# A change to a kernel

A Trainium2 kernel in raw Bass. Each change is traced through the code before it is run; then its result is given, and at the end why.

## The inputs

From the reference program:

~~~python
kernel_name = 'mk_macaron_d2_jaxref_r8_e0b0c8'
~~~

The reference program's inputs, by name, type and shape:

~~~text
L0_attn_x: float32 [4, 512, 128]
L0_attn_wq: float32 [128, 128]
L0_attn_wk: float32 [128, 128]
L0_attn_wv: float32 [128, 128]
L0_attn_out_w: float32 [128, 128]
L0_attn_out_b: float32 [128]
L0_ffn_q_node_w: float32 [15, 128]
L0_ffn_q_node_b: float32 [15]
L0_ffn_q_w1: float32 [16, 128, 64]
L0_ffn_q_b1: float32 [16, 64]
L0_ffn_q_w2: float32 [16, 64, 128]
L0_ffn_q_b2: float32 [16, 128]
L0_ffn_k_node_w: float32 [15, 128]
L0_ffn_k_node_b: float32 [15]
L0_ffn_k_w1: float32 [16, 128, 64]
L0_ffn_k_b1: float32 [16, 64]
L0_ffn_k_w2: float32 [16, 64, 128]
L0_ffn_k_b2: float32 [16, 128]
L0_ffn_v_node_w: float32 [15, 128]
L0_ffn_v_node_b: float32 [15]
L0_ffn_v_w1: float32 [16, 128, 64]
L0_ffn_v_b1: float32 [16, 64]
L0_ffn_v_w2: float32 [16, 64, 128]
L0_ffn_v_b2: float32 [16, 128]
L1_attn_norm_w: float32 [128]
L1_attn_W_in: float32 [128, 512]
L1_attn_conv_w: float32 [256, 4]
L1_attn_conv_b: float32 [256]
L1_attn_W_x: float32 [256, 96]
L1_attn_W_dt: float32 [64, 256]
L1_attn_b_dt: float32 [256]
L1_attn_A_log: float32 [256, 16]
L1_attn_D: float32 [256]
L1_attn_W_out: float32 [256, 128]
L1_ffn_gate_w: float32 [8, 128]
L1_ffn_gate_bias: float32 [8]
L1_ffn_w1: float32 [8, 256, 128]
L1_ffn_w2: float32 [8, 128, 256]
L1_ffn_w3: float32 [8, 256, 128]
L1_ffn_sw1: float32 [256, 128]
L1_ffn_sw2: float32 [128, 256]
L1_ffn_sw3: float32 [256, 128]
~~~

## The kernel

This version passes the check below. Parts that the changes do not touch are left out, as marked.

~~~python
from contextlib import ExitStack
import numpy as np
import concourse.bass as bass
from concourse import mybir
F32 = mybir.dt.float32
F32R = mybir.dt.float32r
BF16 = mybir.dt.bfloat16
ALU = mybir.AluOpType
ACT = mybir.ActivationFunctionType
AX_X = mybir.AxisListType.X
P = 128
T = 512
NT = T // P
BATCHES = 4
PAIRS = BATCHES // 2
LEAVES, LEAF_W, TREES = 16, 64, 3
M1 = LEAVES * LEAF_W // P
STEPS = TREES * M1
EXPERTS, MLPS = 8, 9
MSTEPS = MLPS * 2
HEADS, DH, SLOTS = 16, 8, 6
NSTATE, NHALF = 16, 2
EPS = 1e-5
LEAF_SCALE = float(np.float32(1.0) / np.sqrt(P).astype(np.float32))
HEAD_SCALE = float(1.0 / np.sqrt(np.float32(DH)))
LAYERS = ["ffn", "mha", "ffn", "moe", "mamba", "moe"]
UNITS = [(kind, batch) for kind in LAYERS for batch in range(2)]
COUNT = {kind: sum(1 for u in UNITS if u[0] == kind) for kind in LAYERS}
COUNT["unit"], COUNT["pair"] = len(UNITS), 1
PART_RUNS = [(0, 3, 0), (3, 2, 1), (5, 1, 2)]
QUADS = HEADS // 4
SLOTS_4 = [(0, 0, 4)] + [(qt, h, n) for qt, n in ((1, 2), (2, 1), (3, 1)) for h in range(0, 4, n)]
NS1 = len(SLOTS_4)
STEPS_4 = 2 * NT
NS2 = QUADS * STEPS_4
def heads_plan():
    early, rate = NS1 + 11, 1.5
    jobs = [("slot", n) for n in range(QUADS * NS1)]
    for quad in range(QUADS):
        jobs.insert((quad + 1) * NS1 + quad + 2, ("turn", quad))
    plan = {-1: jobs[:early]}
    for step in range(NS2):
        at = [int(early + rate * (step + n)) for n in range(2)]
        plan[step] = jobs[at[0]:at[1]]
        if step % STEPS_4 == 5 and step > STEPS_4:
            plan[step].append(("rows", step // STEPS_4 - 1))
    plan[NS2] = [("rows", QUADS - 1)]
    return plan
HEADS_PLAN = heads_plan()
RING_OF_4 = len(HEADS_PLAN[-1]) - 8
HEADS_JOBS = [job for step in sorted(HEADS_PLAN) for job in HEADS_PLAN[step]]
DVE_STAGES = {0: "stats", 2: "rows", 4: "rms", 6: "low", 8: "first", 10: "second", 12: "third",
              14: "fourth", 15: "ranks", 16: "combine", 17: "row"}
POOL_STAGES = {0: "guess", 3: "rms", 8: "exp 0", 9: "exp 1", 10: "exp 2", 11: "exp 3"}
ACT_STAGES = {5: "high", 8: "exp 0"}
PE_STAGES = {4: "turn", 7: "first", 9: "second", 11: "third", 13: "fourth", 18: "weights"}
HEAD_DVE_STAGES = {0: "stats", 2: "rows", 6: "low", 7: "first", 9: "second", 10: "third", 11: "fourth", 12: "k first",
                   14: "k second", 15: "k rest", 16: "k last"}
HEAD_ACT_STAGES = {5: "high", 10: "q 0", 11: "q 1", 12: "q 2", 15: "k 0", 16: "k 1", 17: "k 2"}
HEAD_PE_STAGES = {4: "turn", 7: "first", 9: "second", 12: "k first", 14: "k second"}
FFN_LAG = 7
SPLIT_AT = (0, list(range(8, 24, 2))[:EXPERTS])
MOE_LAG = 2
ATTEND_AT = {0: [("values", 0)], 1: [("score", 2), ("turn", 1)], 3: [("turn", 2), ("score", 3)],
             5: [("weigh", 0), ("weigh", 1), ("weigh", 2), ("turn", 3)], 7: [("weigh", 3)]}
EXPS = [f"exp {t}" for t in range(NT)]
HEAD_PARTS = [f"{side} {c}" for side in "qk" for c in range(3)]
HEAD_ROTATIONS = ["first", "second", "k first", "k second"]
HEAD_RESIDUALS = ["third", "fourth", "k rest", "k last"]
HEAD_LAG = 11
def stage_at(table, i, kind):
    late = ("turn", "high", "low")
    if kind == "mha" and table is not POOL_STAGES:
        for own, ahead in ((DVE_STAGES, HEAD_DVE_STAGES), (ACT_STAGES, HEAD_ACT_STAGES), (PE_STAGES, HEAD_PE_STAGES)):
            if table is own:
                return ahead.get(i)
    if kind == "mamba":
        kept = late + ("stats", "rows", "rms", "guess")
        table = {n + 2 * (name in late): name for n, name in table.items() if name in kept}
    return table.get(i)
MAX_ROW = SLOTS * DH
class Signal:
    def __init__(self, sem, kind, per, step=1):
        self.sem, self.kind, self.per, self.step = sem, kind, per, step
        self.made = 0
    def by(self, instruction):
        self.made += 1
        instruction.then_inc(self.sem, self.step)
    def at(self, k, i):
        assert 0 <= k * self.per + i and i < self.per and k < COUNT[self.kind]
        return (k * self.per + i + 1) * self.step
    def whole(self):
        assert self.made == self.per * COUNT[self.kind], (self.made, self.per, self.kind)
def program(nc, A, out):
    with ExitStack() as ctx:
        def sb(name, shape, dt=F32, stack=ctx):
            return stack.enter_context(nc.sbuf_tensor(name, shape, dt))
        def sem(name):
            return ctx.enter_context(nc.semaphore(name))
        bank = ctx.enter_context(nc.psum_tensor("bank", [P, 8, T], F32))
# ... lines 101 to 127 left out
        identb, mask_qk, mask_kq = cbf[:, 0, :], cbf[:, 1, :], cbf[:, 2, :]
        tree = sb("tree", [96, TREES, P], BF16)
        pick = sb("pick", [96, 32], BF16)
        X = sb("X", [P, 2, NT, P])
        xn = sb("xn", [P, 2, NT, P])
        xT = [sb(f"xT_{s}", [P, 2, T], F32R) for s in "hl"]
        R = sb("R", [P, 2, TREES, T], BF16)
# ... lines 135 to 157 left out
        ROUTED = EXPERTS * MW1
# ... lines 159 to 176 left out
        s.close()
        s = ExitStack()
        m_sl = sb("m_sl", [P, 2, T], F32, s)
        m_t = sb("m_t", [P, 2, T], F32, s)
        m_h = sb("m_h", [P, 3, T], F32, s)
        m_yT = sb("m_yT", [P, T], F32, s)
        s.close()
        s = ExitStack()
        a_q = sb("a_q", [P, HEADS // 2, T], BF16, s)
        a_k = sb("a_k", [P, HEADS, T], BF16, s)
        a_v = sb("a_v", [P, NT, HEADS, 32], F32, s)
        a_p = sb("a_p", [P, 4, 2, T], F32, s)
        rope = sb("rope", [P, 2, T], F32, s)
        a_o = sb("a_o", [P, T], F32, s)
        a_mx = sb("a_mx", [P, QUADS, NT, 4], F32, s)
        a_mr = sb("a_mr", [P, NT, 4], F32, s)
        a_mp = sb("a_mp", [P, QUADS, NT, 3, 4], BF16, s)
        a_rec = sb("a_rec", [P, NT, 4], F32, s)
        s.close()
# ... lines 196 to 198 left out
        def a_rot(p):
            return [xn[:, b].rearrange("p t d -> p (t d)") for b in (p, 1 - p)]
# ... lines 201 to 218 left out
        stack_dram = nc.dram_tensor("stack_dram", [2, 2, P // 2, HEADS // 2, T], BF16, kind="Internal").ap()
        max_dram = nc.dram_tensor("max_dram", [QUADS, 12, T], BF16, kind="Internal").ap()
        signals = []
        def sig(name, kind, per, step=1):
            signals.append(Signal(sem(name), kind, per, step))
            return signals[-1]
# ... lines 225 to 272 left out
        f_pv = sig("f_pv", "ffn", NT)
        w_in = [sig(f"w_in_{n}", "pair", EXPERTS // 2, 16) for n in range(2)]
        w_hi = sig("w_hi", "pair", EXPERTS)
        w_lo = sig("w_lo", "pair", EXPERTS)
        m_a = sig("m_a", "moe", MSTEPS)
        m_b = sig("m_b", "moe", MSTEPS)
# ... lines 279 to 283 left out
        m_y = sig("m_y", "moe", 1)
        m_ytr = sig("m_ytr", "moe", 1)
        m_res = sig("m_res", "moe", 1)
        a_proj = sig("a_proj", "mha", 4)
        a_took = sig("a_took", "mha", 4)
        a_vpr = sig("a_vpr", "mha", 1)
        a_rotd = sig("a_rotd", "mha", 2)
        a_prt = sig("a_prt", "mha", 6)
        a_res = sig("a_res", "mha", 4)
        a_fill = sig("a_fill", "pair", 3)
        a_vok = sig("a_vok", "mha", 1)
        a_wr = sig("a_wr", "mha", 12, 16)
        a_ldq = [sig(f"a_ldq_{n}", "mha", 1, 16) for n in range(2)]
        a_ldk = [sig(f"a_ldk_{n}", "mha", 2, 16) for n in range(2)]
        a_rld = sig("a_rld", "pair", 1, 16)
        a_s1 = sig("a_s1", "mha", QUADS * NS1)
        a_m1 = sig("a_m1", "mha", QUADS * NS1)
        a_mpt = sig("a_mpt", "mha", QUADS)
        a_mtr = sig("a_mtr", "mha", QUADS)
        a_mok = sig("a_mok", "mha", QUADS)
        a_mwr = sig("a_mwr", "mha", QUADS, 16)
        a_mld = [sig(f"a_mld_{n}", "mha", 2, 16) for n in range(QUADS)]
        a_s2 = sig("a_s2", "mha", NS2)
# ... lines 307 to 346 left out
        NU = len(UNITS)
        def runs_on(u):
            return UNITS[u] in (("ffn", 0), ("moe", 0))
        def done_before(u):
            return 4 * sum(not runs_on(v) for v in range(u))
        def unit_end(eng, j, u):
            if runs_on(u):
                return
            eng.drain().then_inc(unit_done, 1)
            if u < NU - 1:
                eng.wait_ge(unit_done, done_before(u + 1))
            else:
                eng.wait_ge(pair_done, j + 1)
        def drive(m):
            return bank[:, (1, 6)[m], :]
        def job_bank(i):
            return (4, 5, 2, 3)[i % 4] if i < RING_OF_4 else 4 + i % 2
        def flat(ap):
            return ap.rearrange("p a b -> p (a b)")
        numbers = [x.num for x in (unit_done, x_in, x_out, x_next, dve_step)] + [x.sem.num for x in signals]
        assert numbers == list(range(unit_done.num, unit_done.num + len(numbers)))
        block = ctx.enter_context(nc.Block())
        NSMALL = 18
        @block.sync
        def _(sp):
            def load(dst, name, signal, part=slice(None)):
                sp.dma_start(dst, A[name][:, part] if name == "mw" else A[name]).then_inc(arrived[signal], 16)
# ... lines 374 to 386 left out
            for side, name in enumerate(("q_rows", "k_rows")):
                for odd in range(2):
                    sp.dma_start(stack_dram[side, odd, MAX_ROW:], A[name][:, odd]).then_inc(rows_in, 16)
            sp.wait_ge(rows_in, 64)
            with sp.Fori(0, PAIRS) as j:
# ... lines 392 to 397 left out
                for u, (kind, p) in enumerate(UNITS):
                    k = kth[u]
                    if kind == "mha":
                        if k % 2 == 0:
                            sp.wait_ge(unit_done, done_before(u))
                        else:
                            sp.wait_ge(a_s2.sem, a_s2.at(k - 1, NS2 - 1))
                        sp.wait_ge(a_wr.sem, a_wr.at(k, 11))
                        for n in range(2):
                            pairs = slice(4 * n, 4 * n + 4)
                            a_ldq[n].by(sp.dma_start(a_q[:, pairs], stack_dram[0].rearrange("o r h t -> (o r) h t")[:, pairs]))
                            for odd in range(2):
                                a_ldk[n].by(sp.dma_start(a_k[64 * odd:64 * odd + 64, 8 * n + odd:8 * n + 8:2],
                                                         stack_dram[1, odd][:, pairs]))
                        for quad in range(QUADS):
                            sp.wait_ge(a_mok.sem, a_mok.at(k, quad))
                            a_mwr.by(sp.dma_start(max_dram[quad], a_mT))
                            sp.wait_ge(a_mwr.sem, a_mwr.at(k, quad))
                            for odd in range(2):
                                r = 64 * odd + MAX_ROW
                                a_mld[quad].by(sp.dma_start(a_q[r:r + 3, 2 * quad:2 * quad + 2],
                                                      max_dram[quad].rearrange("(c h o) t -> o c h t", c=3, o=2)[odd]))
                    if u + 1 < NU and UNITS[u + 1][0] == "mha":
                        k = kth[u + 1]
# ... lines 422 to 424 left out
                        for side in range(2):
                            sp.wait_ge(a_prt.sem, a_prt.at(k, 3 * side + 2))
                            for slot, n, part in PART_RUNS:
                                for odd in range(2):
                                    src = a_parts[64 * odd:64 * odd + 64]
                                    src = src[:, part:part + 1].to_broadcast([64, n, T]) if side == 0 else src[:, 0:n]
                                    dst = stack_dram[side, odd, DH * slot:DH * (slot + n)]
                                    a_wr.by(sp.dma_start(dst.rearrange("(c d) h t -> (d h) c t", c=n), src))
                    if u == NU - 1:
                        sp.wait_ge(m_res.sem, m_res.at(k - 1, 0))
# ... lines 435 to 446 left out
        def _(pool):
            pool.memset(half[:], -0.5)
            pool.memset(euler[:], float(np.exp(np.float32(1.0))))
            pool.memset(cparts[:], 0.0)
            pool.wait_ge(arrived["small_in"], 16 * NSMALL)
            for c in range(4):
                nc.gpsimd.tensor_scalar(taps[:, c, :], ident[:], conv_w[:, 1, c:c + 1], None, ALU.mult) \
                    .then_inc(taps_done, 1)
                pool.wait_ge(taps_done, c + 1)
            pool.drain().then_inc(setup_done, 1)
            pool.wait_ge(setup_done, 3)
            def prologue(u, stage):
                if u == NU:
                    return
                kind, p = UNITS[u]
                k = kth[u]
                if stage == "guess":
                    pool.wait_ge(g_var.sem, g_var.at(u, 0))
                    g_rsq.by(nc.gpsimd.tensor_tensor(y0, ve, half[:, :, 0], ALU.pow))
                if stage == "rms" and kind == "mamba":
                    pool.wait_ge(r_var.sem, r_var.at(k, 0))
                    r_rsq.by(nc.gpsimd.tensor_tensor(y0, ve, half[:, :, 0], ALU.pow))
                if stage in EXPS and kind == "moe" and UNITS[u - 1][0] == "moe":
                    t = EXPS.index(stage)
                    pool.wait_ge(e_sub.sem, e_sub.at(k, 0))
                    e_exp.by(nc.gpsimd.tensor_tensor(gexp[:, t], euler[:, t], glog[:, t], ALU.pow))
            def hand_over(u, i):
                if u + 1 < NU:
                    prologue(u + 1, stage_at(POOL_STAGES, i, UNITS[u + 1][0]))
            with pool.Fori(0, PAIRS) as j:
                prologue(0, "guess")
                for u, (kind, p) in enumerate(UNITS):
                    k = kth[u]
                    if kind == "ffn":
                        prologue(u + 1, "guess")
                    if kind == "moe":
                        for i in range(MSTEPS):
                            hand_over(u, i - MOE_LAG * p)
                    if kind == "mha":
                        if k % 2 == 0:
                            for odd in (1, 0):
                                other = a_k[64 * (1 - odd):64 * (1 - odd) + 64, odd::2]
                                a_fill.by(nc.gpsimd.memset(other.bitcast(F32), 0.0))
                                pool.wait_ge(a_fill.sem, a_fill.at(0, 1 - odd))
                        prologue(u + 1, "guess")
                        if k % 2 == 0:
                            a_fill.by(nc.gpsimd.memset(a_v[:, :, :, DH:32], 1.0))
                    if kind == "mamba":
                        n_fill.by(nc.gpsimd.memset(n_xp[:, :, 0:3], 0.0))
                        pool.wait_ge(n_mids.sem, n_mids.at(k, 0))
                        n_bcm.by(nc.gpsimd.tensor_copy(n_bc[32:64], n_mid[64:96]))
                        pool.wait_ge(n_bcm.sem, n_bcm.at(k, 0))
                        pool.wait_ge(n_us.sem, n_us.at(k, 0))
                        n_a1.by(nc.gpsimd.tensor_scalar(n_low[:], n_u[:], -0.5, 1.0, ALU.mult, ALU.add))
                        pool.wait_ge(n_a1.sem, n_a1.at(k, 0))
                        n_lows.by(nc.gpsimd.tensor_tensor(n_low[:], n_low[:], n_u[:], ALU.mult))
                        for n in range(2 * NSTATE):
                            m = n % 2
                            pool.wait_ge(n_scan.sem, n_scan.at(k, n))
                            pool.wait_ge(n_csc.sem, n_csc.at(k, n // 2))
                            if n >= 2:
                                pool.wait_ge(n_ya.sem, n_ya.at(k, n - 2))
                            n_hcs.by(nc.gpsimd.tensor_tensor(n_hc[:, m, :], n_h[:, m, :], n_cs[:, n // 2 % 2, :],
                                                             ALU.mult))
                            if m == 1:
                                hand_over(u, n // 2)
                    unit_end(pool, j, u)
        @block.scalar
        def _(act):
            def arrival(signal):
                act.wait_ge(arrived[signal], 16 * (NSMALL if signal == "small_in" else 1))
            def bias_part(first, src):
                bias_rows = biasw[first:P]
                nc.scalar.activation(bias_rows, src[first:P], ACT.Copy).then_inc(bias_act, 1)
            for n, (signal, dst, src) in enumerate(splits):
                arrival(signal)
                nc.scalar.activation(dst[0], src, ACT.Copy).then_inc(split_done, 1)
                if n == 0:
                    arrival("bias_in")
# ... lines 526 to 540 left out
            def prologue(j, u, stage):
                if u == NU:
                    return
                kind, p = UNITS[u]
                k = kth[u]
                if stage == "high":
                    act.wait_ge(g_tr.sem, g_tr.at(u, 0))
                    g_xh.by(act.activation(xT[0][:, p, :], bank[:, 7, :], ACT.Copy,
                                           scale=norm_w if kind == "mamba" else 1.0))
                if stage == "exp 0" and kind == "moe" and UNITS[u - 1][0] != "moe":
                    act.wait_ge(e_sub.sem, e_sub.at(k, 0))
                    for t in range(NT):
                        e_exp.by(act.activation(gexp[:, t], glog[:, t], ACT.Exp))
                if stage in HEAD_PARTS and kind == "mha":
                    side, c = divmod(HEAD_PARTS.index(stage), 3)
                    if c == 0:
                        act.wait_ge(a_rotd.sem, a_rotd.at(k, side))
                    else:
                        act.wait_ge(a_res.sem, a_res.at(k, 2 * side + c - 1))
                    if side == 1 and c == 0:
                        act.wait_ge(a_wr.sem, a_wr.at(k, 5))
                    a_prt.by(act.activation(a_parts[:, c, :], a_rot(p)[0], ACT.Copy))
# ... lines 563 to 598 left out
            def probs(j, k, qt):
                act.wait_ge(f_max.sem, f_max.at(k, qt))
                if qt >= 2:
                    act.wait_ge(f_ptr.sem, f_ptr.at(k, qt - 2))
                f_prob.by(act.activation(f_p[:, qt % 2, :], bank[:, 5, :], ACT.Exp, bias=f_s[:, 1, qt:qt + 1],
                                         scale=LEAF_SCALE, accum_out=f_s[:, 2, qt:qt + 1]))
            def copy_pT(j, k, qt):
                act.wait_ge(f_ptr.sem, f_ptr.at(k, qt))
                f_pok.by(act.activation(f_pT[:, :, qt * P:(qt + 1) * P],
                                        bank[:, 6, :].rearrange("p (t q) -> p t q", t=NT), ACT.Copy))
# ... lines 609 to 621 left out
            def mha(j, u, k):
                hand_over(j, u, 5)
                max_rows(k, 0)
                for s_ in range(NS2):
                    g, kt = s_ // (2 * NT), s_ // 2 % NT
                    w = T - kt * P
                    act.wait_ge(a_s2.sem, a_s2.at(k, s_))
                    if s_ >= 4:
                        act.wait_ge(a_pv.sem, a_pv.at(k, (s_ - 4) // 2))
                    b = 2 * (s_ % 2)
                    a_e2.by(act.activation(a_p[:, s_ % 4, :, 0:w], bank[:, b:b + 2, 0:w], ACT.Exp))
# ... lines 633 to 641 left out
                a_cok.by(act.activation(a_o[:], bank[:, 0, :], ACT.Copy))
            def max_rows(k, quad):
                act.wait_ge(a_mtr.sem, a_mtr.at(k, quad))
                if quad >= 1:
                    act.wait_ge(a_mwr.sem, a_mwr.at(k, quad - 1))
                b = job_bank(HEADS_JOBS.index(("turn", quad)))
                a_mok.by(act.activation(a_mT, bank[0:12, b, 0:T // 2].bitcast(BF16), ACT.Copy))
            def heads_out(k, g):
                act.wait_ge(a_pv.sem, a_pv.at(k, NT * g + NT - 1))
                if g >= 1:
                    act.wait_ge(a_otr.sem, a_otr.at(k, g - 1))
                a_osb.by(act.activation(a_o[:], bank[:, 6, :], ACT.Copy))
# ... lines 654 to 691 left out
            def hand_over(j, u, i):
                if u + 1 < NU:
                    prologue(j, u + 1, stage_at(ACT_STAGES, i, UNITS[u + 1][0]))
# ... lines 695 to 701 left out
        def _(dve):
            V = nc.vector
            for n, (_, dst, src) in enumerate(splits):
                dve.wait_ge(split_done, n + 1)
                V.tensor_tensor(dst[1], src, dst[0].bitcast(F32), ALU.subtract).then_inc(low_done, 1)
                if n == 0:
                    dve.wait_ge(bias_act, 1)
# ... lines 709 to 719 left out
            def step(j, ins):
                steps[0] += 1
                ins.then_inc(dve_step, 1)
                dve.wait_ge(dve_step, steps[0])
            def newton(j):
                step(j, V.tensor_tensor(y2, y0, y0, ALU.mult))
                step(j, V.tensor_tensor(y2, y2, ve, ALU.mult))
                step(j, V.tensor_scalar(y2, y2, -0.5, 1.5, ALU.mult, ALU.add))
                step(j, V.tensor_tensor(rstd, y2, y0, ALU.mult))
            def stats(j, src):
                for t in range(NT):
                    ins = V.bn_stats(st[:, t, :], src[:, t, :])
                step(j, ins)
                for t in range(NT):
                    ins = V.bn_aggr(mv[:, t, :], st[:, t, :])
                step(j, ins)
# ... lines 736 to 800 left out
            def per_token(v):
                return v.unsqueeze(2).to_broadcast([P, NT, EXPERTS])
            def scores(j):
                step(j, V.tensor_reduce(gsum, gexp, AX_X, ALU.add))
                step(j, V.reciprocal(grec, gsum))
                step(j, V.tensor_tensor(gsc, gexp, per_token(grec), ALU.mult))
                step(j, V.tensor_tensor(gbi, gsc, gate_b[:].unsqueeze(1).to_broadcast([P, NT, EXPERTS]), ALU.add))
            def ranks(j, cmp):
                full = [P, NT, EXPERTS, EXPERTS]
                other = gbi.unsqueeze(2).to_broadcast(full)
                own = gbi.unsqueeze(3).to_broadcast(full)
                V.tensor_tensor(cmp[:, 0], other, own, ALU.is_gt)
                step(j, V.tensor_tensor(cmp[:, 1], other, own, ALU.is_equal))
                step(j, V.tensor_tensor(cmp[:, 1], cmp[:, 1], tri[:].unsqueeze(1).to_broadcast(full), ALU.mult))
                step(j, V.tensor_tensor(cmp[:, 0], cmp[:, 0], cmp[:, 1], ALU.add))
                step(j, V.tensor_reduce(grank, cmp[:, 0], AX_X, ALU.add))
            def combine(j):
                step(j, V.scalar_tensor_tensor(gcmb, grank, 1.5, gsc, ALU.is_lt, ALU.mult))
                step(j, V.tensor_copy(cparts[:, :, 0:8], gcmb))
                step(j, V.tensor_tensor(gr1, gcmb, cparts[:, :, 0:8], ALU.subtract))
                step(j, V.tensor_copy(cparts[:, :, 32:40], gr1))
                step(j, V.tensor_tensor(gr2, gr1, cparts[:, :, 32:40], ALU.subtract))
                e_prt.by(V.tensor_copy(cparts[:, :, 64:72], gr2))
            def add_rows(j, p, src, scale=1.0):
                return V.scalar_tensor_tensor(flat(X[:, p]), src, scale, flat(X[:, p]), ALU.mult, ALU.add)
            def ffn(j, u, k, p):
# ... lines 827 to 857 left out
            def rows_of_v(k):
                dve.wait_ge(f_vtr.sem, f_vtr.at(k, 0))
                f_vok.by(V.tensor_copy(f_v[:], bank[:, 3, :].rearrange("p (t d) -> p t d", t=NT)))
            def weighted(j, k, p):
                dve.wait_ge(f_prob.sem, f_prob.at(k, 3))
                step(j, V.reciprocal(f_s[:, 3, :], f_s[:, 2, :]))
                step(j, V.tensor_scalar(f_s[:, 4, :], f_s[:, 3, :], 0.5, None, ALU.mult))
                dve.wait_ge(f_pv.sem, f_pv.at(k, NT - 1))
                for qt in range(NT):
                    ins = V.scalar_tensor_tensor(X[:, p, qt, :], bank[:, 4, qt * P:(qt + 1) * P], f_s[:, 4, qt:qt + 1],
                                                 X[:, p, qt, :], ALU.mult, ALU.add)
                step(j, ins)
            def score_max(j, k, qt):
                dve.wait_ge(f_sco.sem, f_sco.at(k, qt))
                step(j, V.tensor_reduce(f_s[:, 0, qt:qt + 1], bank[:, 5, :], AX_X, ALU.max))
                f_max.by(V.tensor_scalar(f_s[:, 1, qt:qt + 1], f_s[:, 0, qt:qt + 1], -LEAF_SCALE, None, ALU.mult))
# ... lines 874 to 892 left out
            def mixed(j, k, p):
                dve.wait_ge(m_ytr.sem, m_ytr.at(k, 0))
                m_res.by(add_rows(j, p, bank[:, 7, :], 0.5))
                dve.wait_ge(m_res.sem, m_res.at(k, 0))
# ... lines 897 to 914 left out
            def normalise(j, k, g):
                dve.wait_ge(a_otr.sem, a_otr.at(k, g))
                if g >= 1:
                    dve.wait_ge(a_norm.sem, a_norm.at(k, g - 1))
                src = bank[:, job_bank(HEADS_JOBS.index(("rows", g))), :].rearrange("p (t c w) -> p t c w", t=NT, c=4)
                step(j, V.reciprocal(a_rec[:], src[:, :, :, DH]))
                a_norm.by(V.tensor_tensor(a_rows[:, :, 32 * g:32 * g + 32].rearrange("p t (c d) -> p t c d", d=DH),
                                          src[:, :, :, 0:DH], a_rec[:].unsqueeze(3).to_broadcast([P, NT, 4, DH]),
                                          ALU.mult))
            def rotate(j, k, p, side, c):
                dve.wait_ge(a_rld.sem, a_rld.at(0, 0))
                dve.wait_ge(a_proj.sem, a_proj.at(k, 2 * side + c))
                if side == 1:
                    dve.wait_ge(a_prt.sem, a_prt.at(k, 2))
                full, other = a_rot(p)
                a_took.by(V.scalar_tensor_tensor((full, other)[c], bank[:, 7, :], HEAD_SCALE if side == 0 else 1.0,
                                                 rope[:, c, :], ALU.mult, ALU.mult))
                if c == 1:
                    dve.wait_ge(a_took.sem, a_took.at(k, 2 * side + 1))
                    a_rotd.by(V.tensor_tensor(full, full, other, ALU.add))
            def residual(k, p, side, c):
                dve.wait_ge(a_prt.sem, a_prt.at(k, 3 * side + c))
                a_res.by(V.tensor_tensor(a_rot(p)[0], a_rot(p)[0], a_parts[:, c, :], ALU.subtract))
            def head_job(j, k, job, n):
                if job == "rows":
                    normalise(j, k, n)
                if job == "slot":
                    quad, (qt, h0, nh) = n // NS1, SLOTS_4[n % NS1]
                    w = (qt + 1) * P
                    dve.wait_ge(a_s1.sem, a_s1.at(k, n))
                    src = bank[:, job_bank(HEADS_JOBS.index((job, n))), 0:nh * w].rearrange("p (h w) -> p h w", w=w)
                    a_m1.by(V.tensor_reduce(a_mx[:, quad, qt, h0:h0 + nh], src, AX_X, ALU.max, negate=True))
                    if n % NS1 == NS1 - 1:
                        max_parts(j, k, quad)
            def max_parts(j, k, quad):
                dve.wait_ge(a_m1.sem, a_m1.at(k, quad * NS1 + NS1 - 1))
                step(j, V.tensor_copy(a_mp[:, quad, :, 0, :], a_mx[:, quad]))
                step(j, V.tensor_tensor(a_mr[:], a_mx[:, quad], a_mp[:, quad, :, 0, :], ALU.subtract))
                step(j, V.tensor_copy(a_mp[:, quad, :, 1, :], a_mr[:]))
                step(j, V.tensor_tensor(a_mx[:, quad], a_mr[:], a_mp[:, quad, :, 1, :], ALU.subtract))
                a_mpt.by(V.tensor_copy(a_mp[:, quad, :, 2, :], a_mx[:, quad]))
            def mamba(j, u, k, p):
                V.tensor_tensor(X[:, p], X[:, p], xn[:, p], ALU.add)
# ... lines 958 to 1014 left out
            def hand_over(j, u, i):
                if u + 1 < NU:
                    prologue(j, u + 1, stage_at(DVE_STAGES, i, UNITS[u + 1][0]))
# ... lines 1018 to 1025 left out
        def _(pe):
            mm = nc.tensor.matmul
            pe.wait_ge(setup_done, 3)
            def product(dst, w, x, start=True, stop=True):
                mm(dst, w[0], x[0], start=start, stop=False)
                mm(dst, w[0], x[1], start=False, stop=False)
                return mm(dst, w[1], x[0], start=False, stop=stop)
            def xs(p):
                return [xT[0][:, p, :], xT[1][:, p, :]]
            def rows(dst, src, idn):
                for t in range(NT):
                    ins = nc.tensor.transpose(dst(t), src(t), idn)
                return ins
            def back(b, src):
                return rows(lambda t: bank[:, b, t * P:(t + 1) * P], lambda t: src[:, t * P:(t + 1) * P], ident[:])
            def prologue(j, u, stage):
                if u == NU:
                    return
                kind, p = UNITS[u]
                k = kth[u]
                if stage == "turn":
                    pe.wait_ge(g_xn.sem, g_xn.at(u, 0))
                    src = xm[p] if kind == "mamba" else xn[:, p]
                    g_tr.by(rows(lambda t: bank[:, 7, t * P:(t + 1) * P], lambda t: src[:, t, :], ident[:]))
                if kind == "ffn":
                    if stage == "first":
                        pe.wait_ge(g_xl.sem, g_xl.at(u, 0))
                        t_sc.by(product(bank[0:96, 7, :], [rw[0][:, 0:96], rw[1][:, 0:96]], xs(p)))
                    if stage == "second":
                        pe.wait_ge(t_bit.sem, t_bit.at(k, 0))
                        t_cnt.by(mm(bank[:, 7, :], tree[:, 0, :], dbit[:], start=True, stop=True))
                    if stage in ("third", "fourth"):
                        t = ("third", "fourth").index(stage) + 1
                        pe.wait_ge(t_sel.sem, t_sel.at(k, t - 1))
                        t_cnt.by(mm(bank[:, 7, :], tree[:, t, :], dbit[:], start=True, stop=True))
                if kind == "mha" and stage in HEAD_ROTATIONS:
                    n = HEAD_ROTATIONS.index(stage)
                    if n == 0:
                        pe.wait_ge(g_xl.sem, g_xl.at(u, 0))
                    else:
                        pe.wait_ge(a_took.sem, a_took.at(k, n - 1))
                    a_proj.by(product(bank[:, 7, :], [aw[c][:, n, :] for c in range(2)], xs(p)))
                if kind == "moe":
                    if stage == "first":
                        pe.wait_ge(g_xl.sem, g_xl.at(u, 0))
                        for t in range(NT):
                            x = [xT[c][:, p, t * P:(t + 1) * P] for c in range(2)]
                            ins = product(bank[:, 7, t * EXPERTS:(t + 1) * EXPERTS], x,
                                          [rw[0][:, 96:104], rw[1][:, 96:104]])
                        e_log.by(ins)
                    if stage == "weights":
                        pe.wait_ge(e_prt.sem, e_prt.at(k, 0))
                        tr = bank[0:96, 7, 0:T // 2].bitcast(BF16)
                        e_tr.by(rows(lambda t: tr[:, t * P:(t + 1) * P], lambda t: cparts[:, t, :], identb))
            def ready(j, u):
                kind, p = UNITS[u]
                pe.wait_ge(g_xl.sem, g_xl.at(u, 0))
# ... lines 1083 to 1116 left out
            def attend(j, k, items):
                for what, qt in items:
                    if what == "values":
                        pe.wait_ge(f_evh.sem, f_evh.at(k, 2))
                        f_vtr.by(back(3, f_vT))
                    else:
                        {"score": score, "turn": turn, "weigh": weigh}[what](j, k, qt)
            def score(j, k, qt):
                if qt == 0:
                    pe.wait_ge(f_evl.sem, f_evl.at(k, 1))
                else:
                    pe.wait_ge(f_prob.sem, f_prob.at(k, qt - 1))
                f_sco.by(product(bank[:, 5, :], [f_q[c][:, qt * P:(qt + 1) * P] for c in range(2)],
                                 [f_k[c][:] for c in range(2)]))
            def turn(j, k, qt):
                pe.wait_ge(f_prob.sem, f_prob.at(k, qt))
                if qt:
                    pe.wait_ge(f_pok.sem, f_pok.at(k, qt - 1))
                f_ptr.by(rows(lambda t: bank[:, 6, t * P:(t + 1) * P],
                              lambda t: f_p[:, qt % 2, t * P:(t + 1) * P], ident[:]))
            def weigh(j, k, qt):
                pe.wait_ge(f_pok.sem, f_pok.at(k, qt))
                pe.wait_ge(f_vok.sem, f_vok.at(k, 0))
                for kt in range(NT):
                    ins = mm(bank[:, 4, qt * P:(qt + 1) * P], f_pT[:, kt, qt * P:(qt + 1) * P], f_v[:, kt, :],
                             start=kt == 0, stop=kt == NT - 1)
                f_pv.by(ins)
            def moe(j, u, k, p):
# ... lines 1145 to 1148 left out
                for i in range(MSTEPS + 2):
                    if i < MSTEPS:
# ... lines 1151 to 1157 left out
                        if m == 0 and e < EXPERTS:
                            if e == 0:
                                pe.wait_ge(e_row.sem, e_row.at(k, 0))
                            if e >= 2:
                                pe.wait_ge(m_hs.sem, m_hs.at(k, i - 3))
                            m_cr.by(mm(bank[:, 4 + e % 2, :], pick[:, e:e + 1].to_broadcast([96, P]), R[0:96, p, 0, :],
                                       start=True, stop=True))
                    if i >= 2:
                        i2 = i - 2
                        e, m = divmod(i2, 2)
                        pe.wait_ge(m_hs.sem, m_hs.at(k, i2))
                        if i2 == 0 and p == 1:
                            pe.wait_ge(m_y.sem, m_y.at(k - 1, 0))
                        m_s2.by(mm(bank[:, 6, :], mw2[:, e, m, :], m_h[:, i2 % 3, :],
                                   start=i2 == 0, stop=i2 == MSTEPS - 1))
                    hand_over(j, u, i - MOE_LAG * p)
# ... lines 1174 to 1177 left out
            def rows_of_y(k):
                pe.wait_ge(m_y.sem, m_y.at(k, 0))
                m_ytr.by(back(7, m_yT))
            def mha(j, u, k, p):
                x = xs(p)
                ready(j, u)
                for t in range(NT):
                    ins = product(bank[:, 6, t * P:(t + 1) * P], [xT[c][:, p, t * P:(t + 1) * P] for c in range(2)],
                                  [aw[c][:, 4, :] for c in range(2)])
                a_vpr.by(ins)
                pe.wait_ge(a_fill.sem, a_fill.at(0, 1))
                rows_of_half(k, 0)
                for n, (job, which) in enumerate(HEADS_PLAN[-1]):
                    head_job(k, job, which)
                    if n == 1:
                        hand_over(j, u, 4)
                for s_ in range(NS2 + 3):
                    if s_ < NS2:
                        g, kt, pair = s_ // (2 * NT), s_ // 2 % NT, s_ % 2
                        w = T - kt * P
                        if s_ % STEPS_4 == 0:
                            pe.wait_ge(a_mld[g].sem, a_mld[g].at(k, 1))
                        if s_ >= 2:
                            pe.wait_ge(a_e2.sem, a_e2.at(k, s_ - 2))
                        for n in range(2):
                            h = 4 * g + 2 * pair + n
                            b = 2 * (s_ % 2) + n
                            mm(bank[:, b, 0:w], a_k[:, h, kt * P:(kt + 1) * P], a_q[:, h // 2, kt * P:T],
                               start=True, stop=False)
                            ins = mm(bank[:, b, 0:P], identb, mask_kq, start=False, stop=True)
                        a_s2.by(ins)
                        for job, which in HEADS_PLAN[s_]:
                            head_job(k, job, which)
                    if s_ >= 3 and s_ % 2 == 1:
                        q_ = (s_ - 3) // 2
                        g, kt = divmod(q_, NT)
                        pe.wait_ge(a_e2.sem, a_e2.at(k, 2 * q_ + 1))
                        if kt == 0 and g >= 1:
                            pe.wait_ge(a_osb.sem, a_osb.at(k, g - 1))
                        if q_ == 0:
                            pe.wait_ge(a_vok.sem, a_vok.at(k, 0))
                            pe.wait_ge(a_fill.sem, a_fill.at(0, 2))
                        for c in range(4):
                            ring = (2 * q_ + c // 2) % 4
                            ins = mm(bank[32 * c:32 * c + 32, 6, kt * P:T], a_v[:, kt, 4 * g + c, :],
                                     a_p[:, ring, c % 2, 0:T - kt * P], start=kt == 0, stop=kt == NT - 1)
                        a_pv.by(ins)
                    if s_ > HEAD_LAG + 6:
                        hand_over(j, u, s_ - HEAD_LAG)
                head_job(k, "rows", QUADS - 1)
                pe.wait_ge(a_norm.sem, a_norm.at(k, 3))
                a_ctr.by(rows(lambda t: bank[:, 0, t * P:(t + 1) * P], lambda t: a_rows[:, t, :], ident[:]))
                pe.wait_ge(a_cok.sem, a_cok.at(k, 0))
                for t in range(NT):
                    ins = mm(bank[:, 2, t * P:(t + 1) * P], a_o[:, t * P:(t + 1) * P], owT[:], start=True, stop=True)
                a_out.by(ins)
            def rows_of_half(k, n):
                pe.wait_ge(a_ldq[n].sem, a_ldq[n].at(k, 0))
                pe.wait_ge(a_ldk[n].sem, a_ldk[n].at(k, 1))
            def bank_free(k, i):
                if i < RING_OF_4:
                    i -= 2
                if i >= 2:
                    job, n = HEADS_JOBS[i - 2]
                    signal = {"slot": a_m1, "turn": a_mok, "rows": a_norm}[job]
                    pe.wait_ge(signal.sem, signal.at(k, n))
            def head_job(k, job, n):
                i = HEADS_JOBS.index((job, n))
                b = job_bank(i)
                bank_free(k, i)
                if job == "slot":
                    quad, (qt, h0, nh) = n // NS1, SLOTS_4[n % NS1]
                    if quad == 2 and n % NS1 == 0:
                        rows_of_half(k, 1)
                    w = (qt + 1) * P
                    for c in range(nh):
                        h = 4 * quad + h0 + c
                        mm(bank[:, b, c * w:(c + 1) * w], a_q[:, h // 2, qt * P:(qt + 1) * P], a_k[:, h, 0:w],
                           start=True, stop=False)
                        ins = mm(bank[:, b, c * w + qt * P:(c + 1) * w], identb, mask_qk, start=False, stop=True)
                    a_s1.by(ins)
                if job == "turn":
                    pe.wait_ge(a_mpt.sem, a_mpt.at(k, n))
                    tr = bank[0:12, b, 0:T // 2].bitcast(BF16)
                    a_mtr.by(rows(lambda t: tr[:, t * P:(t + 1) * P], lambda t: flat(a_mp[:, n, t]), identb))
                if job == "rows":
                    pe.wait_ge(a_osb.sem, a_osb.at(k, n))
                    a_otr.by(back(b, a_o))
            def mamba(j, u, k, p):
# ... lines 1267 to 1272 left out
                for c in range(4):
                    ins = mm(bank[:, 5, :], taps[:, c, :], n_xp[:, 1, c:c + T], start=c == 0, stop=c == 3)
                n_cvp.by(ins)
                for m in range(2):
                    pe.wait_ge(n_sil.sem, n_sil.at(k, 2 + m))
                    ins = mm(bank[0:96, 4, :], wx[:, m, :], n_xc[:, m, :], start=m == 0, stop=m == 1)
                n_xdb.by(ins)
                pe.wait_ge(n_dtc.sem, n_dtc.at(k, 0))
                for m in range(2):
                    n_dtp.by(mm(bank[:, m, :], wdt[:, m, :], n_dtr[:], start=True, stop=True))
                pe.wait_ge(n_bcp.sem, n_bcp.at(k, 0))
                pe.wait_ge(n_bcm.sem, n_bcm.at(k, 0))
# ... lines 1285 to 1308 left out
            def hand_over(j, u, i):
                if u + 1 < NU:
                    prologue(j, u + 1, stage_at(PE_STAGES, i, UNITS[u + 1][0]))
# ... lines 1312 to 1319 left out
def constants():
# ... lines 1321 to 1329 left out
    mask_kq = np.where(later.T, f(-1e9), f(0))
# ... lines 1331 to 1356 left out
    def parts(v):
        got = []
        for _ in range(3):
            got.append(v.astype(bf).astype(f))
            v = v - got[-1]
        return got
# ... lines 1363 to 1370 left out
    for n, part in enumerate(parts(-slopes[:, None] * pos[None, :])):
        q_rows[9 + n] = part
        k_rows[9 + n] = 1
    def by_parity(rows):
        return rows.reshape(16, HEADS // 2, 2, T).transpose(0, 2, 1, 3).astype(bf)
    return {"rope": rope, "ident": eye, "tri": tri,
# ... lines 1377 to 1382 left out
    def zeros(*shape):
        return np.zeros(shape, f)
# ... lines 1385 to 1419 left out
    for at, name in ((13, "conv_b"), (15, "b_dt"), (17, "D")):
# ... lines 1421 to 1425 left out
def kernel(**inputs):
# ... lines 1427 to 1432 left out
    for name, a in layouts({n: _np.asarray(v) for n, v in inputs.items()}).items():
        a = _np.ascontiguousarray(a)
        arrays[f"in_{name}_dram"] = a
        args[name] = nc.dram_tensor(f"in_{name}_dram", a.shape, _mybir.dt.from_np(a.dtype), kind="ExternalInput").ap()
    out = nc.dram_tensor("out_dram", (BATCHES, NT, P, P), F32, kind="ExternalOutput").ap()
# ... lines 1438 to 1441 left out
~~~

## The check

Each version is built for the chip and then run in the instruction-level simulator with its race detector on. The run must end, and the outputs must be finite and agree with the reference within bounds. A version can fail by a data race, a semaphore race, a deadlock, NaN or inf, wrong values, a read of memory that it has not written, or a refusal by the build. The simulator fills memory that was never written with NaN and refuses most reads of bytes that still belong to an earlier tile. The race detector takes semaphore waits and drains, with what follows from them, as order. Queue order serves between TensorE's matmuls and transposes, except in the row-tile case below; on another engine it does not order a compute instruction's write after an earlier compute instruction's read, whatever the distance. It also counts as data races, when nothing orders them, two engines on one PSUM bank and 32-partition quadrant, reads included; two matmuls from different row tiles of one tiling mode into one bank and quadrant; and two Pool instructions in which different Q7 cores both read or both write the same 16 partitions, the cores being counted from each operand's start partition. A wait on an engine's compute instruction covers its earlier compute instructions. Most reads of SBUF or PSUM bytes last written under another tensor's name are refused, padding included.

## Change 1, to the kernel above

~~~diff
--- before.py
+++ after.py
@@ -183,7 +183,8 @@
         s.close()
         s = ExitStack()
         a_q = sb("a_q", [P, HEADS // 2, T], BF16, s)
-        a_k = sb("a_k", [P, HEADS, T], BF16, s)
+        a_k = sb("a_k", [P, HEADS // 2, T], BF16, s)
+        sb("w_stage_home", [P, HEADS // 2, T], BF16, s)
         a_v = sb("a_v", [P, NT, HEADS, 32], F32, s)
         a_p = sb("a_p", [P, 4, 2, T], F32, s)
         rope = sb("rope", [P, 2, T], F32, s)
@@ -290,11 +291,11 @@
         a_rotd = sig("a_rotd", "mha", 2)
         a_prt = sig("a_prt", "mha", 6)
         a_res = sig("a_res", "mha", 4)
-        a_fill = sig("a_fill", "pair", 3)
+        a_fill = sig("a_fill", "pair", 1)
         a_vok = sig("a_vok", "mha", 1)
         a_wr = sig("a_wr", "mha", 12, 16)
         a_ldq = [sig(f"a_ldq_{n}", "mha", 1, 16) for n in range(2)]
-        a_ldk = [sig(f"a_ldk_{n}", "mha", 2, 16) for n in range(2)]
+        a_ldk = [sig(f"a_ldk_{n}", "mha", 1, 16) for n in range(2)]
         a_rld = sig("a_rld", "pair", 1, 16)
         a_s1 = sig("a_s1", "mha", QUADS * NS1)
         a_m1 = sig("a_m1", "mha", QUADS * NS1)
@@ -359,6 +360,9 @@
                 eng.wait_ge(pair_done, j + 1)
         def drive(m):
             return bank[:, (1, 6)[m], :]
+        def head(rows, h):
+            at = 64 * (h % 2)
+            return rows[at:at + 64, h // 2, :]
         def job_bank(i):
             return (4, 5, 2, 3)[i % 4] if i < RING_OF_4 else 4 + i % 2
         def flat(ap):
@@ -406,9 +410,7 @@
                         for n in range(2):
                             pairs = slice(4 * n, 4 * n + 4)
                             a_ldq[n].by(sp.dma_start(a_q[:, pairs], stack_dram[0].rearrange("o r h t -> (o r) h t")[:, pairs]))
-                            for odd in range(2):
-                                a_ldk[n].by(sp.dma_start(a_k[64 * odd:64 * odd + 64, 8 * n + odd:8 * n + 8:2],
-                                                         stack_dram[1, odd][:, pairs]))
+                            a_ldk[n].by(sp.dma_start(a_k[:, pairs], stack_dram[1].rearrange("o r h t -> (o r) h t")[:, pairs]))
                         for quad in range(QUADS):
                             sp.wait_ge(a_mok.sem, a_mok.at(k, quad))
                             a_mwr.by(sp.dma_start(max_dram[quad], a_mT))
@@ -483,11 +485,6 @@
                         for i in range(MSTEPS):
                             hand_over(u, i - MOE_LAG * p)
                     if kind == "mha":
-                        if k % 2 == 0:
-                            for odd in (1, 0):
-                                other = a_k[64 * (1 - odd):64 * (1 - odd) + 64, odd::2]
-                                a_fill.by(nc.gpsimd.memset(other.bitcast(F32), 0.0))
-                                pool.wait_ge(a_fill.sem, a_fill.at(0, 1 - odd))
                         prologue(u + 1, "guess")
                         if k % 2 == 0:
                             a_fill.by(nc.gpsimd.memset(a_v[:, :, :, DH:32], 1.0))
@@ -1185,7 +1182,6 @@
                     ins = product(bank[:, 6, t * P:(t + 1) * P], [xT[c][:, p, t * P:(t + 1) * P] for c in range(2)],
                                   [aw[c][:, 4, :] for c in range(2)])
                 a_vpr.by(ins)
-                pe.wait_ge(a_fill.sem, a_fill.at(0, 1))
                 rows_of_half(k, 0)
                 for n, (job, which) in enumerate(HEADS_PLAN[-1]):
                     head_job(k, job, which)
@@ -1201,10 +1197,10 @@
                             pe.wait_ge(a_e2.sem, a_e2.at(k, s_ - 2))
                         for n in range(2):
                             h = 4 * g + 2 * pair + n
-                            b = 2 * (s_ % 2) + n
-                            mm(bank[:, b, 0:w], a_k[:, h, kt * P:(kt + 1) * P], a_q[:, h // 2, kt * P:T],
-                               start=True, stop=False)
-                            ins = mm(bank[:, b, 0:P], identb, mask_kq, start=False, stop=True)
+                            mm(bank[:, 2 * (s_ % 2) + n, 0:w], head(a_k, h)[:, kt * P:(kt + 1) * P],
+                               head(a_q, h)[:, kt * P:T], start=True, stop=False)
+                        for n in range(2):
+                            ins = mm(bank[:, 2 * (s_ % 2) + n, 0:P], identb, mask_kq, start=False, stop=True)
                         a_s2.by(ins)
                         for job, which in HEADS_PLAN[s_]:
                             head_job(k, job, which)
@@ -1216,7 +1212,7 @@
                             pe.wait_ge(a_osb.sem, a_osb.at(k, g - 1))
                         if q_ == 0:
                             pe.wait_ge(a_vok.sem, a_vok.at(k, 0))
-                            pe.wait_ge(a_fill.sem, a_fill.at(0, 2))
+                            pe.wait_ge(a_fill.sem, a_fill.at(0, 0))
                         for c in range(4):
                             ring = (2 * q_ + c // 2) % 4
                             ins = mm(bank[32 * c:32 * c + 32, 6, kt * P:T], a_v[:, kt, 4 * g + c, :],
@@ -1233,7 +1229,7 @@
                 a_out.by(ins)
             def rows_of_half(k, n):
                 pe.wait_ge(a_ldq[n].sem, a_ldq[n].at(k, 0))
-                pe.wait_ge(a_ldk[n].sem, a_ldk[n].at(k, 1))
+                pe.wait_ge(a_ldk[n].sem, a_ldk[n].at(k, 0))
             def bank_free(k, i):
                 if i < RING_OF_4:
                     i -= 2
@@ -1252,7 +1248,7 @@
                     w = (qt + 1) * P
                     for c in range(nh):
                         h = 4 * quad + h0 + c
-                        mm(bank[:, b, c * w:(c + 1) * w], a_q[:, h // 2, qt * P:(qt + 1) * P], a_k[:, h, 0:w],
+                        mm(bank[:, b, c * w:(c + 1) * w], head(a_q, h)[:, qt * P:(qt + 1) * P], head(a_k, h)[:, 0:w],
                            start=True, stop=False)
                         ins = mm(bank[:, b, c * w + qt * P:(c + 1) * w], identb, mask_qk, start=False, stop=True)
                     a_s1.by(ins)
~~~

### Trace

1. Hunks, in order.
 - `a_k` becomes `[P, HEADS // 2, T]` BF16, and `w_stage_home` of the same shape is allocated after it on stack `s`.
 - `a_fill` goes from 3 to 1 per pair; each `a_ldk` goes from 2 to 1 per unit.
 - New helper `head(rows, h)`: partitions 64·(h % 2) to +64, column block h // 2.
 - On the sync queue, two `a_k` loads per half become one 128-partition load.
 - On Pool, both `a_k` memsets and their waits go.
 - PE drops `a_fill.at(0, 1)`.
 - The second-pass scores contract 64 rows in banks 2·(s_ % 2) + n, with the two masks moved after both scores.
 - The `a_v` wait becomes `a_fill.at(0, 0)`, and `rows_of_half` waits `a_ldk[n].at(k, 0)`.
 - Slot matmuls use `head` for both operands.

2. Space. Old `a_k` is 16·512·2 = 16384 bytes per partition. New `a_k` is 8192 and `w_stage_home` 8192. The sum is equal, so `a_v`, `a_p`, `rope` and the rest keep their offsets. No printed line reads `w_stage_home`. What aliases that home is in lines left out. No printed instruction writes that upper half during mha any longer, so no new overlap comes from it.

3. Is each head's data in the place `head` looks? The old load put `stack_dram[1, odd][:, pairs]` in heads 8n+odd, 8n+odd+2, and so on. Pair 4n+i therefore holds head 8n+2i+odd, that is, index h // 2 with parity h % 2. The new load views `stack_dram[1]`, shape [2, 64, 8, 512], as `(o r) h t`: strides 64·4096 and 4096 merge to 128 rows. Head 0 is rows 0-63 of pair 0, head 5 rows 64-127 of pair 2, head 15 rows 64-127 of pair 7. `a_q` was already loaded this way. The mapping agrees.

4. Are all 64 rows of `a_k` written before being read, now that the memsets are gone? Rows 0-47 in DRAM come from `PART_RUNS`, slots 0-2, 3-4 and 5, eight rows each, for both parities. Rows 48-63 come from `A[name][:, odd]`, covered by `rows_in` at 64. The sync queue waits `a_wr.at(k, 11)`, which is (12k+12)·16, the full count. Loads n=0 and n=1 together fill pairs 0-3 and 4-7 on all partitions, so every byte read carries the name `a_k`.

5. Does the product change? Formerly 128 rows were contracted with zeros in the other parity's half of `a_k`. Now the 64 live rows alone are contracted. The dropped terms were zero times finite `a_q`. `a_mld` still writes `a_q` at 64·odd+48 to +3, inside `head(a_q, h)` for both parities. The sum is the same.

6. Semaphore counts. `a_fill` is made once, by the `a_v` memset at k=0; 1·1 satisfies `whole`, and `.at(0, 0)` is 1. Each `a_ldk[n]` is made once for k=0 and once for k=1: 2 = 1·2, with wait values 16 and 32. For k=1 the loads wait `a_s2.at(0, 31)`, well after the k=0 waits on 16. A second increment cannot fill in for the first: k=1's load is issued after PE has passed `rows_of_half(0, n)`. The DMA increments by 16, and the full count means the data has landed.

7. Can the load overwrite live `a_k`? At k=0, `unit_done` at `done_before(u)` stands before it. At k=1, the wait on step 31's last matmul stands before it. That instruction follows every slot job in PE order: 22 early jobs, then 1.5 per step, so all 48 slots and turns are issued by then. A wait on an engine's compute instruction covers its earlier compute instructions. Closed.

8. Removed Pool block: the waits that go are Pool's own on `a_fill` and PE's on 2. They ordered only the zero halves. Pool still does `prologue(u + 1, "guess")` and then the `a_v` memset, writing elements 8-31 of each head, and PE waits for it at q_ = 0. The Pool order that this wait leans on is as before. Pool reaches mha 0 after the barrier at the end of ffn 1, so the memset does not meet older users of the bytes.

9. Operand legality. `head(a_k, h)` and `head(a_q, h)` both start at partition 0 or both at 64, with 64 rows. The Trainium skill asks that the row position match the operands' start, at 0/32/64/96. Outputs are 128 partitions by at most 512 fp32, one bank. Slot qt=0: 4·128 = 512; qt=1: 2·256; qt=3: 512. Legal.

10. Row tiles, the sharpest question. Second pass, s_=0: head 0 (rows 0-63) goes to bank 0 and head 1 (rows 64-127) to bank 1; then the full-height masks go to banks 0 and 1. s_=1: heads 2, 3 go to banks 2, 3. s_=31: heads 14, 15 go to banks 2, 3. Parity equals n, so banks 0 and 2 see only the lower row tile and banks 1 and 3 only the upper one. The two adjacent row tiles never share a bank.

11. Slots: do two row tiles meet in one bank? Slot 0 has nh=4: head 0 lower in bank 4, mask with 128 rows, head 1 upper in bank 4, mask, and so on. Between any two scores stands `identb` by `mask_qk`, which occupies all row groups. The hazard named is between different row tiles of one tiling mode; the 128-row mask is another mode and takes queue order from the score before and to the score after. The chain lower, full, upper is ordered. For nh=1 the next head mostly goes to another bank, also past a mask. The early slots in banks 2 and 3 end in masks before s_=1 writes there.

12. Accumulation bits. In a slot, `start=True` for head c+1 clears bits over the bank, but head c's mask has already added. In the second pass each bank gets one `start=True` and then its own mask on columns 0:P; moving the masks later crosses no other start in that bank. `a_s2` sits on the mask to the second bank, which is the last of the four, so ACT's read of both banks is covered.

13. Second-pass reuse: `a_e2.at(k, s_ - 2)` is still waited before banks are rewritten. `a_mld[g].at(k, 1)` still precedes quad g's reads, and `rows_of_half(k, 1)` precedes quad 2's slots. No new wait points backwards, so no cycle is added.

14. Forecast: no fault follows from the printed lines. The riskiest new access is the pair of row tiles sharing one bank inside one slot, closed by the full-height mask matmul between each two scores. A pass is expected, with some doubt left for how strictly that chain is read.

Verdict before the run: it passes the check (chance of passing: 82 in 100).

### Result

The version failed with a data race.

~~~text
PsumBankConflict: PSUM bank conflict (core 0): PE WRITE(bank) and the earlier PE WRITE(bank) both use PSUM bank 4, partitions 0-31, and nothing orders them: the earlier instruction is PE instruction #487 and engine PE is only synchronized with PE instructions through #474. PSUM collision: two Tensor Engine matmuls from different row tiles (stationary operands at SBUF partitions 0 and 64, tiling mode 64x128) write the same PSUM bank quadrant (partitions 0-127 and 0-127) without ordering. The PE array runs different row tiles of one tiling mode concurrently; on trn2 this is NRT error 1004 (PSUM_COLLISION) at 4 or more fp32 columns per matmul and silently wrong sums at 1-2 columns.
Prior Instruction I-4741 :  PE Matmult wait:S[a_ldk_0]>=16 out=[dt.float32@bank_set+2048:[[4096, 128], [1, 128]]] in=[dt.bfloat16@a_k_set:[[4096, 64], [1, 128]], dt.bfloat16@a_q_set:[[4096, 64], [1, 128]]] start_tensor_calc=True stop_tensor_calc=False tile_size=(64, 128) tile_position=(0, 0) 
Current Instruction I-4743 :  PE Matmult out=[dt.float32@bank_set+2176:[[4096, 128], [1, 128]]] in=[dt.bfloat16@a_k_set+262144:[[4096, 64], [1, 128]], dt.bfloat16@a_q_set+262144:[[4096, 64], [1, 128]]] start_tensor_calc=True stop_tensor_calc=False tile_size=(64, 128) tile_position=(64, 0) 
~~~

## Trying a fix

Both instructions are slot 0 of quad 0. The prior one writes `bank_set+2048`, bank 4 column 0, from rows 0-63 (head 0); the current one writes +2176, bank 4 column 128, from rows 64-127 (head 1; 262144 = 64 · 4096). Step 11 found this meeting but took the mask between them as order. For the check, a matmul of another mode holds nothing back between two row tiles of mode 64x128. Change 1 set it off by giving both slot operands `head(...)`. Every slot with `nh` 4 or 2 has the same slip: three per quad. A repair must supply a completion wait at each parity change. Issuing even heads first leaves one such wait per slot and keeps columns, slot count and job plan. The second pass keeps one parity per bank, and `bank_free` orders successive slots.

~~~diff
--- before.py
+++ after.py
@@ -299,4 +299,5 @@
         a_rld = sig("a_rld", "pair", 1, 16)
         a_s1 = sig("a_s1", "mha", QUADS * NS1)
+        a_even = sig("a_even", "mha", QUADS * 3)
         a_m1 = sig("a_m1", "mha", QUADS * NS1)
         a_mpt = sig("a_mpt", "mha", QUADS)
@@ -1247,5 +1248,8 @@
                         rows_of_half(k, 1)
                     w = (qt + 1) * P
-                    for c in range(nh):
+                    for c in (*range(0, nh, 2), *range(1, nh, 2)):
+                        if c == 1:
+                            a_even.by(ins)
+                            pe.wait_ge(a_even.sem, a_even.at(k, 3 * quad + n % NS1))
                         h = 4 * quad + h0 + c
                         mm(bank[:, b, c * w:(c + 1) * w], head(a_q, h)[:, qt * P:(qt + 1) * P], head(a_k, h)[:, 0:w],
~~~

The last even-head mask raises `a_even`, and PE waits for it before the first odd head, so the lower tile's writes are complete. Slots 0, 1 and 2 of four quads give 12 signals per unit, indices 0-11 in order; `whole` sees 24. `a_s1` stays on the last mask. Each later increment follows the previous wait. The risks are one more semaphore, likely reset with the rest in left-out lines, and a second fault hidden behind this one. Chance of passing: 85 in 100.

The patched version passed the check.

The run bears out the missing order between row tiles as the fault; it does not test the wait and the heads' new order apart, and the patched version was not run on a chip. The patch cures the fault. In 12 slots per unit PE now waits for its own mask before the odd heads. The plan's "A repair must supply a completion wait at each parity change" says too much: a drain there, or a separate bank for each parity, would also meet the rule. That `a_even` is reset with the rest is a guess at left-out lines, marked "likely".

## Why change 1 failed

The deciding rule stands in the check's text and on the Trainium skill's page "PSUM — Partial Sum Buffer": software must order different row tiles of one tiling mode that write one bank and quadrant, and disjoint columns do not help. Full-height scores over zero-filled halves protected these lines before. That page measured unordered writes on trn2: error 1004 at 4 or more columns. Whether the mask between them would keep them apart on a chip was not run.

The trace in hindsight. Step 11 went wrong. It found the pair, then closed it with "The chain lower, full, upper is ordered." It assumed, without support, that an intervening matmul of another tiling mode orders the two half-height ones. The check's text says queue order serves between TensorE's matmuls and transposes, "except in the row-tile case below"; it exempts nothing for a matmul in between. `SLOTS_4` with `h = 4 * quad + h0 + c`, set beside `64 * (h % 2)`, showed the conflict, and no wait stood inside the slot's loop.

The last sentence of step 11, that the early slots in banks 2 and 3 "end in masks before s_=1 writes there", leans on the same idea. Its conclusion holds for another reason: `bank_free` makes the early job after the first turn wait for `a_m1` of slot 12, which covers those slots.

Step 14 named this very place as the riskiest and repeated the same closing. Step 10's reading of the second pass, one parity per bank, holds: the patched version keeps those lines and passes.

To carry over. When a matmul's contraction is cut from 128 rows to 64-row halves, list the row tiles that write each PSUM bank and quadrant: different halves of one tiling mode in one bank and quadrant need an order made by semaphore waits or a drain, and a full-height matmul between them in the queue does not count as one for the check.
